# A change to a kernel

A Trainium2 kernel in raw Bass. Each change is traced through the code before it is run; then its result is given, and at the end why.

## The kernel

This version passes the check below. Parts that the changes do not touch are left out, as marked.

~~~python
from contextlib import ExitStack
import concourse.bass as bass
from concourse import mybir
F32 = mybir.dt.float32
F32R = mybir.dt.float32r
ALU = mybir.AluOpType
ACT = mybir.ActivationFunctionType
P = 128
KT = 2
D = KT * P
GB = 4
COLS = GB * P
# ... lines 13 to 28 left out
def wait(engine, semaphore, count):
    if not isinstance(count, int) or count > 0:
        engine.wait_ge(semaphore, count)
def rounded_parts(engine, chain, high, low, value):
    sem, n = chain
    engine.tensor_copy(high, value).then_inc(sem, 1)
    engine.wait_ge(sem, n + 1)
    engine.tensor_tensor(low, value, high.bitcast(F32), ALU.subtract).then_inc(sem, 1)
    return sem, n + 2
def transform_weights_and_rows(nc, taps, tap_dft, xT, conv1_wT, bn1, identity, row_dft, weights_f, spectra):
    with ExitStack() as ctx:
        def sb(name, shape, dt=F32):
            return ctx.enter_context(nc.sbuf_tensor("tr_" + name, shape, dt))
        def sem(name):
            return ctx.enter_context(nc.semaphore("tr_" + name))
        def bank(name):
            return ctx.enter_context(nc.psum_tensor("tr_" + name, [P, COLS], F32))
# ... lines 46 to 56 left out
        tp = [sb(f"taps_parts_{i}", [STACK, COLS], F32R) for i in range(2)]
# ... lines 58 to 67 left out
        w_raw, dft_raw, ident, all_ones, diag, tdft_raw = views
# ... lines 69 to 102 left out
        def _(sp):
            for dst, src in ((w_raw, conv1_wT), (bn[:, 0:4], bn1), (dft_raw, row_dft), (ident, identity),
# ... lines 105 to 134 left out
        def _(pool):
# ... lines 136 to 140 left out
            for n, (to, of, other, op) in enumerate(((3, 3, 4, ALU.add), (3, 3, 5, ALU.pow), (0, 0, 3, ALU.mult),
                                                     (2, 2, 0, ALU.mult), (1, 1, 2, ALU.subtract))):
# ... lines 143 to 147 left out
            def step(q, j, t):
                pool.wait_ge(s_xh, q + 1)
                pool.tensor_tensor(xp[j % 2][1][:], x[j % 2][:], xp[j % 2][0][:].bitcast(F32), ALU.subtract).then_inc(s_xl, 1)
            pairs(pool, step)
        @block.scalar
        def _(act):
            def x_high(q, j, t):
# ... lines 155 to 157 left out
                act.activation(xp[j % 2][0][:], x[j % 2][:], ACT.Copy).then_inc(s_xh, 1)
            def taps_high(q, j, t):
                act.wait_ge(s_t[j % 2], 48 * (2 * t + j // 2 + 1))
                for half in range(2):
                    if later(q, 1):
                        act.wait_ge(s_tm, 2 * (q - 1) + half + 1)
                    act.activation(tp[half][:], raw[j % 2][:, half * COLS:(half + 1) * COLS], ACT.Copy).then_inc(s_th, 1)
# ... lines 165 to 167 left out
            def step(q, j, t):
# ... lines 169 to 176 left out
                for half in range(2):
                    act.wait_ge(s_tm, 2 * q + half + 1)
                    act.activation(spectrum[j % 2][:, half * COLS:(half + 1) * COLS], t_banks[half][0:ROWS, :], ACT.Copy).then_inc(s_te, 1)
# ... lines 180 to 183 left out
        def _(dve):
            dve.wait_ge(s_pool, 3)
            dve.wait_ge(s_bn, 5)
            for n in range(2):
                for k in range(KT):
                    at_ = n * D + k * P
                    dve.tensor_scalar(diag[:, at_:at_ + P], ident, bn[:, n, k:k + 1], None, ALU.mult).then_inc(s_diag, 1)
# ... lines 191 to 197 left out
            for k in range(KT):
                dve.tensor_tensor(w_raw[:, k], w_raw[:, k], b_bank[:, 0:D], ALU.mult).then_inc(s_w, 1)
            dve.tensor_copy(bias[:], b_bank[0:64, D:2 * D]).then_inc(s_w, 1)
            dve.wait_ge(s_w, 9)
            dve.tensor_tensor(bias[32:64, :], b_bank[32:64, D:2 * D], bias[32:64, :].bitcast(F32), ALU.subtract).then_inc(s_w, 1)
            chain = rounded_parts(dve, (s_w, 10), w[0][:], w[1][:], w_raw)
            assert chain[1] == SETUP
            def taps_low(q, j, half):
                dve.wait_ge(s_th, 2 * q + half + 1)
                cols = slice(half * COLS, (half + 1) * COLS)
                dve.tensor_tensor(tp[half][64:STACK, :], raw[j % 2][64:STACK, cols],
                                  tp[half][64:STACK, :].bitcast(F32), ALU.subtract).then_inc(s_tl, 1)
            def spectrum_of(q, j, k):
                dve.wait_ge(s_f, KT * q + k + 1)
                dve.tensor_scalar(spectra[:, k, :, :, bass.ts(q, 2)].rearrange("p r w b -> p b w r"),
                                  f_banks[k][:, 0:2 * WINDOWS * ROWS].rearrange("p (b w r) -> p b w r", b=2, w=WINDOWS),
                                  1.0, None, ALU.mult).then_inc(s_e, 1)
            def step(q, j, t):
                dve.wait_ge(s_hh, q + 1)
                dve.scalar_tensor_tensor(hp[j % 2][1][:].rearrange("p b d -> p (b d)"), c_banks[j % 2][:], 0.0,
                                         hp[j % 2][0][:].rearrange("p b d -> p (b d)").bitcast(F32),
                                         ALU.max, ALU.subtract).then_inc(s_hl, 1)
# ... lines 220 to 231 left out
        def _(pe):
            pe.wait_ge(s_diag, 4)
            for n in range(4):
                mm = nc.tensor.matmul(b_bank[:, n * P:(n + 1) * P], all_ones, diag[:, n * P:(n + 1) * P], start=True, stop=True)
            mm.then_inc(s_bc, 1)
            def conv1(q, j):
# ... lines 238 to 241 left out
                for b in range(2):
# ... lines 243 to 248 left out
                    mm = nc.tensor.matmul(to, ones[:], bias[:], start=False, stop=True)
                mm.then_inc(s_c, 1)
            def dft_of(q, j):
# ... lines 252 to 254 left out
                for k in range(KT):
                    if later(q, 1):
                        pe.wait_ge(s_e, KT * (q - 1) + k + 1)
                    for b in range(2):
                        for n, (l, r) in enumerate(((0, 0), (0, 1), (1, 0))):
                            mm = nc.tensor.matmul(f_banks[k][:, b * size:(b + 1) * size],
                                                  hp[i][l][:, b, k * P:(k + 1) * P], dft[r][:], start=n == 0, stop=n == 2)
                    mm.then_inc(s_f, 1)
# ... lines 263 to 276 left out
def multiply_spectra(nc, spectra, weights_f, products_f):
    with ExitStack() as ctx:
        def sb(name, shape, dt=F32):
            return ctx.enter_context(nc.sbuf_tensor("ms_" + name, shape, dt))
        def sem(name):
            return ctx.enter_context(nc.semaphore("ms_" + name))
# ... lines 283 to 326 left out
        def _(pool):
            def step(f, i, t):
                pool.wait_ge(s_wh, f + 1)
                pool.tensor_tensor(w[i][1][:], w_raw[i][:], w[i][0][:].bitcast(F32), ALU.subtract).then_inc(s_wl, 1)
            frequencies(pool, step)
        @block.scalar
        def _(act):
            def high(f, i, t):
# ... lines 335 to 337 left out
                act.activation(w[i][0][:], w_raw[i][:], ACT.Copy).then_inc(s_wh, 1)
            high(0, 0, 0)
            def step(f, i, t):
                if not (isinstance(f, int) and f + 1 >= FREQS):
                    high(f + 1, 1 - i, t + i)
                for v in range(WINDOWS):
                    act.wait_ge(s_mm, WINDOWS * f + v + 1)
                    wait(act, s_y, 2 * (WINDOWS * f + v))
                    act.activation(b_copy[:], b_banks[v][:], ACT.Copy).then_inc(s_b, 1)
            frequencies(act, step)
        @block.vector
        def _(dve):
            def split(f, v, i):
# ... lines 351 to 354 left out
                dve.tensor_scalar(h[v][0][:], source, 1.0, None, ALU.mult).then_inc(s_hh, 1)
                dve.wait_ge(s_hh, n + 1)
                dve.tensor_tensor(h[v][1][:], source, h[v][0][:].bitcast(F32), ALU.subtract).then_inc(s_hl, 1)
            for v in range(WINDOWS):
                split(0, v, 0)
            def step(f, i, t):
                for v in range(WINDOWS):
# ... lines 362 to 370 left out
                    else:
                        dve.tensor_tensor(y[v][:, 0, :], a_banks[v][:, 0, :], b_copy[:, 1, :], ALU.subtract).then_inc(s_y, 1)
# ... lines 373 to 375 left out
        def _(pe):
            def step(f, i, t):
                pe.wait_ge(s_wl, f + 1)
                for v in range(WINDOWS):
# ... lines 380 to 382 left out
                    for r, bank in ((0, a_banks[v]), (1, b_banks[v])):
                        n = 0
                        for a, b in ((0, 0), (0, 1), (1, 0)):
                            for k in range(KT):
                                mm = nc.tensor.matmul(bank[:], h[v][a][:, k, r, :], w[i][b][:, k], start=n == 0, stop=n == 5)
                                n += 1
                    mm.then_inc(s_mm, 1)
            frequencies(pe, step)
def gated_layer_and_graph_layer(nc, xT, adjT, products_f, inverse_dft, bn2, w_seT, w_msgT, w_ihT, w_hhT, w_l1, se_bias,
                                msg_bias, gate_bias, l1_bias, identity, out):
    with ExitStack() as ctx:
        def sb(name, shape, dt=F32):
            return ctx.enter_context(nc.sbuf_tensor("gl_" + name, shape, dt))
        def sem(name):
            return ctx.enter_context(nc.semaphore("gl_" + name))
        def bank(name):
            return ctx.enter_context(nc.psum_tensor("gl_" + name, [P, COLS], F32))
        def pair(name, shape):
            return [sb(f"{name}_{part}", shape, F32R) for part in ("high", "low")]
        w_se = pair("w_se", [P, KT, SE_ROWS])
        w_msg = pair("w_msg", [P, KT, D])
        w_ih = pair("w_ih", [P, 2 * KT, 3 * D])
        w_hh = pair("w_hh", [P, KT, 3 * D])
        w_1 = pair("w_1", [P, KT, D])
        spectra_in = sb("spectra_in", [ROWS, 4 * WINDOWS, D])
        ident = sb("ident", [P, P])
        bse = sb("se_bias_rows", [P, 1])
        bmsg_raw = sb("bmsg_raw", [P, D])
        bmsg = sb("bmsg", [2 * 32, D], F32R)
        ones_raw = sb("ones_raw2", [2 * 32, P])
        ones = sb("ones_rows2", [2 * 32, P], F32R)
        inv_raw = sb("inverse_raw", [ROWS, WINDOWS, P])
        inv = pair("inverse", [ROWS, WINDOWS, P])
        bn_raw = sb("bn2_raw", [P, 4, KT])
        bl1 = sb("bl1", [P, D])
        bg_raw = sb("bg_raw", [P, 8, KT])
# ... lines 419 to 424 stand in the diff
        yf = [spectra_in[:, 0:2 * WINDOWS], spectra_in[:, 2 * WINDOWS:]]
        yfp = pair("yf", [ROWS, 2 * WINDOWS, D])
        xc = sb("xc", [P, KT, COLS])
        xcp = [pair(f"xc{i}", [P, KT, COLS]) for i in range(2)]
        adj = sb("adj", [P, COLS])
        adj_o = sb("adj_o", [P, COLS])
        adjp = pair("adj", [P, COLS])
        se = sb("se", [P, COLS])
        left = sb("left", [P, COLS])
        right = sb("right", [P, COLS])
        e = sb("e", [P, COLS])
        a = sb("a", [P, COLS])
        ap = pair("a", [P, COLS])
        msgp = pair("msg", [P, KT, COLS])
        nmpp = [pair(f"nmp{i}", [P, KT, COLS]) for i in range(2)]
        r = sb("r", [P, KT, COLS])
        z = sb("zg", [P, KT, COLS])
        n = sb("n", [P, KT, COLS])
        u = sb("u", [P, KT, COLS])
        stats = sb("stats", [P, 2, GB, 6])
        moments = sb("moments", [P, 2, GB, 2])
# ... lines 446 to 452 stand in the diff
        def flat(t):
            return t[:].rearrange("p a b -> p (a b)")[:, 0:3 * D]
        def tile_rows(src, k=None):
            return src.rearrange("(k p) m -> p k m", p=P) if k is None else src[k * P:(k + 1) * P, :]
        first_weights = [([p[:] for p in w_msg], res[:, 0:KT, :], tile_rows(w_msgT)),
                         ([p[:] for p in w_se], e[:, 0:KT * SE_ROWS].rearrange("p (k m) -> p k m", k=KT), tile_rows(w_seT))]
        gate_weights = [([p[:, k, :] for p in w_hh], flat(t), tile_rows(w_hhT, k)) for k, t in enumerate((x2, y))]
        gate_weights += [([p[:, k, :] for p in w_ih], flat(t), tile_rows(w_ihT, k)) for k, t in enumerate((r, z, n, u))]
        gate_weights += [([p[:] for p in w_1], res[:, KT:2 * KT, :], tile_rows(w_l1))]
        all_weights = first_weights + gate_weights
        gate_banks = [bank(f"gate_{i}") for i in range(3)]
        work = [bank(f"work_{i}") for i in range(5)]
        s_load = [sem(f"weights_loaded_{j}") for j in range(len(all_weights))]
        s_wh = sem("weight_high")
# ... lines 467 to 472 stand in the diff
        s_yf = [sem(f"spectra_loaded_{j}") for j in range(2)]
        s_ones = sem("ones_written")
        s_bn = sem("bn2_chain")
        s_adj = sem("adj_loaded")
        s_adjo = sem("adj_o_loaded")
        names = {}
# ... lines 479 to 488 stand in the diff
        block = ctx.enter_context(nc.Block())
        def steps(engine, step):
            def at(g, i):
                def has(k):
                    return 0 <= k < GROUPS
                step(g, i, g // 2, has(g), has(g + 1), has(g - 1), has(g - 2))
            for g in (-1, 0, 1):
                at(g, g % 2)
            with engine.Fori(1, GROUPS // 2 - 1) as t:
                for i in range(2):
                    step(2 * t + i, i, t, True, True, True, True)
            for g in range(GROUPS - 2, GROUPS + 2):
                at(g, g % 2)
        @block.sync
        def _(sp):
            def load_x(g, i):
                sp.dma_start(x[1 - i][:], xT[g + 1].rearrange("k p c -> p k c")).then_inc(s_x[1 - i], 16)
            load_x(-1, 1)
            for j, (_, stage, src) in enumerate(first_weights):
                sp.dma_start(stage, src).then_inc(s_load[j], 16)
            for dst, src in ((ident, identity), (bse, se_bias), (bmsg_raw, msg_bias), (bl1, l1_bias),
# ... lines 510 to 512 left out
            def step(g, i, t, now, ahead, behind, last):
                if ahead:
                    for j in range(2):
                        wait(sp, S["yf_low"], 2 * g + j + 1)
                        sp.dma_start(yf[j], products_f[bass.ts(2 * (g + 1) + j, 2)].rearrange("b w f r o -> (f r) (b w) o")).then_inc(s_yf[j], 16)
                    if now:
                        wait(sp, S["u_done"], KT * g)
                        load_x(g, i)
                    wait(sp, S["a"], g + 1)
                    sp.dma_start(adj[:], adjT[g + 1]).then_inc(s_adj, 16)
                if ahead and not now:
                    for j, (_, stage, src) in enumerate(gate_weights, len(first_weights)):
                        sp.dma_start(stage, src).then_inc(s_load[j], 16)
                if behind:
                    wait(sp, S["adj_low"], g - 1)
                    sp.dma_start(adj_o[:], adjT[g - 1]).then_inc(s_adjo, 16)
                if last:
                    sp.wait_ge(S["res"], GB * (g - 1))
                    sp.dma_start(out[bass.ts(g - 2, GB)].rearrange("b n d -> n b d"), res[:]).then_inc(s_out, 16)
            steps(sp, step)
            sp.wait_ge(s_out, 16 * GROUPS)
        @block.gpsimd
        def _(pool):
            pool.memset(ones_raw[:], 0.0).then_inc(s_init, 1)
            pool.memset(left[:], 0.0).then_inc(s_init, 1)
# ... lines 538 to 548 stand in the diff
            def vectors():
                pool.wait_ge(s_vec, 16 * 7)
                chain = [(3, 3, eps[:, 0:KT], ALU.add), (3, 3, minus_half[:, 0:KT], ALU.pow), (0, 0, bn_raw[:, 3], ALU.mult),
                         (2, 2, bn_raw[:, 0], ALU.mult), (1, 1, bn_raw[:, 2], ALU.subtract)]
                for n_done, (to, of, other, op) in enumerate(chain):
                    pool.tensor_tensor(bn_raw[:, to], bn_raw[:, of], other, op).then_inc(s_bn, 1)
                    pool.wait_ge(s_bn, n_done + 1)
                pool.tensor_tensor(bg[:, 0:2, :], bg_raw[:, 0:2, :], bg_raw[:, 3:5, :], ALU.add).then_inc(s_bg, 1)
                pool.tensor_scalar(bg[:, 2, :], bg_raw[:, 2, :], 1.0, None, ALU.mult).then_inc(s_bg, 1)
                pool.tensor_scalar(bg[:, 3, :], bg_raw[:, 5, :], 1.0, None, ALU.mult).then_inc(s_bg, 1)
                pool.wait_ge(s_bg, 3)
                pool.tensor_scalar(bg[:, 0:2, :], bg[:, 0:2, :], 0.5, None, ALU.mult).then_inc(s_bg, 1)
                pool.wait_ge(s_bg, 4)
            def step(g, i, t, now, ahead, behind, last):
                if behind:
                    pool.wait_ge(S["moments"], GB * g)
                    pool.tensor_tensor(rstd[:, 0, :], moments[:, 0, :, 1], eps[:], ALU.add).then_inc(S["var"], 1)
                    pool.wait_ge(S["var"], g)
                    pool.tensor_tensor(rstd[:, 0, :], rstd[:, 0, :], minus_half[:], ALU.pow).then_inc(S["rstd"], 1)
                if ahead:
                    pool.wait_ge(S["x_high"], g + 2)
                    wait(pool, S["pe_z"], KT * g)
                    pool.tensor_tensor(xp[1 - i][1][:], x[1 - i][:], xp[1 - i][0][:].bitcast(F32), ALU.subtract).then_inc(S["x_low"], 1)
                if ahead and not now:
                    vectors()
                if last:
                    pool.wait_ge(S["ymoments"], GB * (g - 1))
                    pool.tensor_tensor(rstd[:, 1, :], moments[:, 1, :, 1], eps[:], ALU.add).then_inc(S["yvar"], 1)
                    pool.wait_ge(S["yvar"], g - 1)
                    pool.tensor_tensor(rstd[:, 1, :], rstd[:, 1, :], minus_half[:], ALU.pow).then_inc(S["yrstd"], 1)
                if behind:
                    pool.wait_ge(S["x2"], GB * g)
                    wait(pool, S["y"], 2 * (g - 1))
                    for b in range(GB):
                        pool.tensor_tensor(x2b[:, b, :], x2[:, b, :], bl1[:], ALU.add).then_inc(S["x2b"], 1)
                if ahead:
                    pool.wait_ge(S["se"], g + 2)
                    wait(pool, S["pe_dist"], g + 1)
                    pool.tensor_tensor(left[0:SE, :], se[0:SE, :], se[0:SE, :], ALU.add).then_inc(S["left"], 1)
                    pool.tensor_scalar(right[0:SE, :], se[0:SE, :], 1.0, None, ALU.mult).then_inc(S["right"], 1)
                    pool.wait_ge(S["right"], 2 * (g + 1) + 1)
                    pool.tensor_tensor(right[64:64 + SE, :], se[64:64 + SE, :], se[64:64 + SE, :], ALU.mult).then_inc(S["right"], 1)
                    pool.wait_ge(S["right"], 2 * (g + 2))
                if behind:
                    pool.wait_ge(S["adj_high"], g)
                    pool.tensor_tensor(adjp[1][:], adj_o[:], adjp[0][:].bitcast(F32), ALU.subtract).then_inc(S["adj_low"], 1)
                if ahead:
                    pool.wait_ge(S["xc_high"], g + 2)
                    pool.tensor_tensor(xcp[1 - i][1][:], xc[:], xcp[1 - i][0][:].bitcast(F32), ALU.subtract).then_inc(S["xc_low"], 1)
            steps(pool, step)
        @block.scalar
# ... lines 600 to 606 stand in the diff
                def gate_tanh(k):
                    act.wait_ge(S["pe_r"], KT * g + k + 1)
                    if k == 0:
                        wait(act, S["n_done"], KT * g)
                    act.activation(r[:, k, :], gate_banks[k][:], ACT.Tanh, bias=bg[:, 0, k:k + 1], scale=0.5).then_inc(S["r_tanh"], 1)
                def spectra_high(j):
                    act.wait_ge(s_yf[j], 16 * (g + 2))
                    wait(act, S["pe_yf"], 2 * (g + 1) + j)
                    act.activation(yfp[0][:], yf[j], ACT.Copy).then_inc(S["yf_high"], 1)
                def conv_nodes(j):
                    act.wait_ge(S["pe_yf"], 2 * (g + 1) + j + 1)
                    act.activation(xc[:, j, :], work[j][:], ACT.Copy).then_inc(S["conv_nodes"], 1)
                def candidate(k):
                    act.wait_ge(S["n_in"], KT * g + k + 1)
                    if k == 0:
                        wait(act, S["nx"], KT * g)
                    act.activation(n[:, k, :], r[:, k, :], ACT.Tanh, bias=bg[:, 2, k:k + 1]).then_inc(S["n_done"], 1)
                def z_tanh(k):
                    act.wait_ge(S["pe_z"], KT * g + k + 1)
                    if k == 0:
                        wait(act, S["zdiff"], KT * g)
                    act.activation(z[:, k, :], gate_banks[0 if k == 0 else 2][:], ACT.Tanh, bias=bg[:, 1, k:k + 1], scale=0.5).then_inc(S["z_tanh"], 1)
                if now:
                    gate_tanh(0)
                if ahead:
# ... lines 632 to 646 stand in the diff
                    act.wait_ge(S["pe_se"], g + 2)
                    wait(act, S["left"], 2 * (g + 1))
                    wait(act, S["right"], 2 * (g + 1))
                    act.activation(se[0:SE_ROWS, :], work[2][0:SE_ROWS, :], ACT.Identity, bias=bse[0:SE_ROWS, :]).then_inc(S["se"], 1)
                    for h in range(2):
                        act.wait_ge(S["pe_msg"], g + 2)
                        wait(act, S["pe_nmp"], g + 1)
                        act.activation(msgp[0][:, h, :], work[h][:], ACT.Relu).then_inc(S["msg_high"], 1)
                if now:
                    gate_tanh(1)
                if ahead:
                    wait(act, S["xc_low"], g + 1)
                    conv_nodes(0)
                    spectra_high(1)
                    act.wait_ge(S["pe_dist"], g + 2)
                    act.activation(e[:], work[2][:], ACT.Exp).then_inc(S["e"], 1)
                if ahead and not now:
                    weights_high(len(first_weights), len(all_weights))
                    act.wait_ge(s_bg, 4)
                    act.wait_ge(s_bn, 5)
                if behind:
# ... lines 668 to 676 stand in the diff
                    candidate(1)
                if ahead:
                    for k in range(KT):
                        act.wait_ge(S["xc_sum"], KT * (g + 1) + k + 1)
                        act.activation(xc[:, k, :], xc[:, k, :], ACT.Relu, bias=bn_raw[:, 1, k:k + 1]).then_inc(S["xc"], 1)
                    act.wait_ge(S["xc"], KT * (g + 2))
                    wait(act, S["pe_z"], KT * g)
                    act.activation(xcp[1 - i][0][:], xc[:], ACT.Copy).then_inc(S["xc_high"], 1)
                    for k in range(KT):
                        act.wait_ge(S["pe_nmp"], g + 2)
                        act.activation(nmpp[1 - i][0][:, k, :], work[3 + k][:], ACT.Copy).then_inc(S["nmp_high"], 1)
                if now:
                    z_tanh(1)
            steps(act, step)
        @block.vector
        def _(dve):
            def weights_low(start, stop):
                for j in range(start, stop):
                    parts, stage, _ = all_weights[j]
                    dve.wait_ge(s_wh, j + 1)
                    dve.tensor_tensor(parts[1], stage, parts[0].bitcast(F32), ALU.subtract).then_inc(s_wl, 1)
# ... lines 698 to 701 left out
            dve.tensor_copy(ones[:], ones_raw[:]).then_inc(s_small, 1)
            dve.tensor_copy(bmsg[:], bmsg_raw[0:64, :]).then_inc(s_small, 1)
            dve.wait_ge(s_small, 4)
            dve.tensor_tensor(bmsg[32:64, :], bmsg_raw[32:64, :], bmsg[32:64, :].bitcast(F32), ALU.subtract).then_inc(s_small, 1)
            def step(g, i, t, now, ahead, behind, last):
                gate_hn = (1, 2)
                gate_in = (2, 0)
                def reset_and_sum(k):
                    dve.wait_ge(S["r_tanh"], KT * g + k + 1)
                    dve.tensor_scalar(r[:, k, :], r[:, k, :], 0.5, 0.5, ALU.mult, ALU.add).then_inc(S["r_done"], 1)
                    dve.wait_ge(S["r_done"], KT * g + k + 1)
                    dve.wait_ge(S["pe_hn"], KT * g + k + 1)
                    dve.scalar_tensor_tensor(r[:, k, :], gate_banks[gate_hn[k]][:], bg[:, 3, k:k + 1], r[:, k, :], ALU.add, ALU.mult).then_inc(S["rn"], 1)
                    dve.wait_ge(S["rn"], KT * g + k + 1)
                    dve.wait_ge(S["pe_in"], KT * g + k + 1)
                    dve.tensor_tensor(r[:, k, :], gate_banks[gate_in[k]][:], r[:, k, :], ALU.add).then_inc(S["n_in"], 1)
                def spectra_low(j):
                    dve.wait_ge(S["yf_high"], 2 * (g + 1) + j + 1)
                    dve.tensor_tensor(yfp[1][:], yf[j], yfp[0][:].bitcast(F32), ALU.subtract).then_inc(S["yf_low"], 1)
                def blend(k, group, i):
# ... lines 722 to 727 stand in the diff
                    dve.tensor_scalar(z[:, k, :], z[:, k, :], 0.5, 0.5, ALU.mult, ALU.add).then_inc(S["z_done"], 1)
                    dve.wait_ge(S["z_done"], KT * group + k + 1)
                    dve.wait_ge(S["diff"], KT * group + k + 1)
                    dve.tensor_tensor(u[:, k, :], z[:, k, :], u[:, k, :], ALU.mult).then_inc(S["zdiff"], 1)
                    dve.wait_ge(S["zdiff"], KT * group + k + 1)
                    dve.wait_ge(S["nx"], KT * group + k + 1)
                    dve.tensor_tensor(u[:, k, :], u[:, k, :], n[:, k, :], ALU.add).then_inc(S["u_done"], 1)
                def norm_stats(which, source, stats_sem, moments_sem, group):
                    for b in range(GB):
                        dve.bn_stats(stats[:, which, b, :], source(b)).then_inc(S[stats_sem], 1)
                    dve.wait_ge(S[stats_sem], GB * (group + 1))
                    dve.memset(carrier[:], 0.0)
                    for b in range(GB):
                        dve.bn_aggr(moments[:, which, b, :], stats[:, which, b, :]).then_inc(S[moments_sem], 1)
                if last:
                    dve.wait_ge(S["pe_out"], g - 1)
                    wait(dve, S["x2b"], GB * (g - 1))
                    wait(dve, S["res"], GB * (g - 2))
                    for h in range(2):
                        dve.tensor_tensor(y[:, 2 * h:2 * h + 2, :].rearrange("p b d -> p (b d)"), work[h][:],
                                          x2b[:, 2 * h:2 * h + 2, :].rearrange("p b d -> p (b d)"), ALU.add).then_inc(S["y"], 1)
                    dve.wait_ge(S["y"], 2 * (g - 1))
                    norm_stats(1, lambda b: y[:, b, :], "ystats", "ymoments", g - 2)
                if behind:
                    dve.wait_ge(S["pe_uT"], g)
                    norm_stats(0, lambda b: work[b // 2][:, (b % 2) * D:(b % 2 + 1) * D], "stats", "moments", g - 1)
# ... lines 754 to 761 stand in the diff
                                          moments[:, 0, b, 0:1], rstd[:, 0, b:b + 1], ALU.subtract, ALU.mult).then_inc(S["x2"], 1)
                if last:
                    dve.wait_ge(S["yrstd"], g - 1)
                    wait(dve, s_out, 16 * (g - 2))
                    for b in range(GB):
                        dve.tensor_scalar(res[:, b, :], y[:, b, :], moments[:, 1, b, 0:1], rstd[:, 1, b:b + 1],
# ... lines 768 to 777 stand in the diff
                    wait(dve, S["pe_dist"], g + 1)
                    dve.scalar_tensor_tensor(left[32:32 + SE, :], se[32:32 + SE, :], -1.0, se[32:32 + SE, :], ALU.mult, ALU.mult).then_inc(S["left"], 1)
                    for h in range(2):
                        dve.wait_ge(S["msg_high"], KT * (g + 1) + h + 1)
                        dve.scalar_tensor_tensor(msgp[1][:, h, :], work[h][:], 0.0, msgp[0][:, h, :].bitcast(F32), ALU.max, ALU.subtract).then_inc(S["msg_low"], 1)
                if ahead:
                    spectra_low(1)
                    dve.wait_ge(S["e"], g + 2)
                    dve.wait_ge(s_adj, 16 * (g + 2))
                    dve.tensor_tensor(a[:], e[:], adj[:], ALU.mult).then_inc(S["a"], 1)
                    dve.wait_ge(S["a"], g + 2)
                    dve.tensor_copy(ap[0][:], a[:]).then_inc(S["a_high"], 1)
# ... lines 790 to 803 stand in the diff
                    dve.wait_ge(S["pe_convT"], g + 2)
                    dve.wait_ge(S["x_high"], g + 2)
                    for k in range(KT):
                        dve.scalar_tensor_tensor(xc[:, k, :], work[k][:], bn_raw[:, 0, k:k + 1], x[1 - i][:, k, :], ALU.mult, ALU.add).then_inc(S["xc_sum"], 1)
                    for k in range(KT):
                        dve.wait_ge(S["nmp_high"], KT * (g + 1) + k + 1)
                        dve.tensor_tensor(nmpp[1 - i][1][:, k, :], work[3 + k][:], nmpp[1 - i][0][:, k, :].bitcast(F32), ALU.subtract).then_inc(S["nmp_low"], 1)
                if now:
                    blend(1, g, i)
            steps(dve, step)
# ... lines 814 to 820 stand in the diff
                    mm = nc.tensor.matmul(out_, l, r_, start=j == 0, stop=j == len(calls) - 1 and not more)
                return mm
            def step(g, i, t, now, ahead, behind, last):
                def weight(w, k, m):
                    return [p[:, k, m * P:(m + 1) * P] for p in w]
                def rows(pair_, k):
                    return [p[:, k, :] for p in pair_]
                def x_terms(m):
                    return [(weight(w_hh, k, m), rows(xp[i], k)) for k in range(KT)]
                def in_terms(m):
                    return ([(weight(w_ih, k, m), rows(xcp[i], k)) for k in range(KT)]
                            + [(weight(w_ih, KT + k, m), rows(nmpp[i], k)) for k in range(KT)])
                def gate_r(k):
                    if k == 0:
                        pe.wait_ge(S["xc_low"], g + 1)
                        pe.wait_ge(S["nmp_low"], KT * (g + 1))
                        wait(pe, S["n_in"], KT * g)
                    else:
                        pe.wait_ge(S["rn"], KT * g + 1)
                    products(gate_banks[k][:], x_terms(k) + in_terms(k)).then_inc(S["pe_r"], 1)
                def gate_n(k):
                    if k == 1:
                        pe.wait_ge(S["n_in"], KT * g + 1)
                    else:
                        wait(pe, S["r_tanh"], KT * g)
                    products(gate_banks[1 + k][:], x_terms(2 * KT + k)).then_inc(S["pe_hn"], 1)
                    if k == 1:
                        pe.wait_ge(S["z_tanh"], KT * g + 1)
                    else:
                        wait(pe, S["z_tanh"], KT * g)
                    products(gate_banks[2 * (1 - k)][:], in_terms(2 * KT + k)).then_inc(S["pe_in"], 1)
                def gate_z(k):
                    if k == 0:
                        pe.wait_ge(S["r_tanh"], KT * g + 1)
                    else:
                        pe.wait_ge(S["rn"], KT * g + 2)
                    products(gate_banks[0 if k == 0 else 2][:], x_terms(KT + k) + in_terms(KT + k)).then_inc(S["pe_z"], 1)
                def transform_back(j):
                    if j == 0:
                        pe.wait_ge(S["msg_low"], KT * (g + 2))
                    pe.wait_ge(S["yf_low"], 2 * (g + 1) + j + 1)
                    spectra = [p[:].rearrange("r (b w) o -> r w b o", w=WINDOWS) for p in yfp]
                    products(work[j][:].rearrange("p (b o) -> p b o", b=2),
                             [([p[:, v, :] for p in inv], [p[:, v] for p in spectra]) for v in range(WINDOWS)]).then_inc(S["pe_yf"], 1)
# ... lines 865 to 871 stand in the diff
                        cols = slice(b * P, (b + 1) * P)
                        mm = products(work[b // 2][:, (b % 2) * D:(b % 2 + 1) * D],
                                      [([p[:, cols] for p in adjp], [p[:, b, :] for p in supp])])
                    mm.then_inc(S["pe_out"], 1)
                if now:
                    gate_r(0)
                if behind:
                    pe.wait_ge(S["u_done"], KT * g)
                    if last:
                        pe.wait_ge(S["y"], 2 * (g - 1))
                    elif now:
                        pe.wait_ge(S["xc_sum"], KT * (g + 1))
                    for b in range(GB):
                        for k in range(KT):
                            at = (b % 2) * D + k * P
                            mm = nc.tensor.transpose(work[b // 2][:, at:at + P], u[:, k, b * P:(b + 1) * P], ident[:])
                    mm.then_inc(S["pe_uT"], 1)
# ... lines 889 to 902 stand in the diff
                    wait(pe, S["e"], g + 1)
# ... lines 904 to 910 stand in the diff
                        products(to, [([p[:, k, b * P:(b + 1) * P] for p in xn], [p[:, k, :] for p in w_msg]) for k in range(KT)], more=True)
                        mm = nc.tensor.matmul(to, ones[:], bmsg[:], start=False, stop=True)
                    mm.then_inc(S["pe_msg"], 1)
                if now:
                    gate_r(1)
                if ahead:
                    transform_back(0)
                    pe.wait_ge(S["left"], 2 * (g + 2))
                    pe.wait_ge(S["right"], 2 * (g + 2))
                    for b in range(GB):
# ... lines 921 to 931 stand in the diff
                if now:
                    gate_n(1)
                if ahead:
                    pe.wait_ge(S["conv_nodes"], 2 * (g + 2))
                    for k in range(KT):
                        for b in range(GB):
                            at = (b % 2) * D + k * P
                            mm = nc.tensor.transpose(work[k][:, b * P:(b + 1) * P], xc[:, b // 2, at:at + P], ident[:])
                    mm.then_inc(S["pe_convT"], 1)
# ... lines 941 to 947 stand in the diff
                            d0 = (b % 2) * D + k * P
                            mm = products(work[3 + k][:, cols],
                                          [([p[:, b // 2, d0:d0 + P] for p in msgp], [p[:, cols] for p in ap])])
                    mm.then_inc(S["pe_nmp"], 1)
                if now:
                    gate_z(1)
            steps(pe, step)
def _fourier_constants():
    import numpy as np
    def waves(at, sign):
        angle = 2 * np.pi * ((at[:, None] * np.arange(FREQS)) % WINDOW) / WINDOW
        both = np.stack([np.cos(angle), sign * np.sin(angle)], axis=2)
        both[:, 0, 1] = np.cos(np.pi * at)
        return both.reshape(len(at), ROWS)
    taps = waves(np.arange(TAPS), 1)
    bits = taps.astype(np.float32).view(np.uint32) & np.uint32(0xFFFFF000)
    high = bits.view(np.float32)
    tap_dft = np.zeros((STACK, ROWS), np.float32)
    tap_dft[0:TAPS] = high
    tap_dft[64:64 + TAPS] = high
# ... lines 968 to 980 left out
def _layouts(inputs):
# ... lines 982 to 997 left out
    return {
        "xT": x.reshape(GROUPS, GB, P, KT, P).transpose(0, 3, 4, 1, 2).reshape(GROUPS, KT, P, COLS),
        "adjT": adj.reshape(GROUPS, GB, P, P).transpose(0, 3, 1, 2).reshape(GROUPS, P, COLS),
# ... lines 1001 to 1016 left out
def kernel(**inputs):
# ... lines 1018 to 1024 left out
    out = nc.dram_tensor("out", (GROUPS * GB, P, D), F32, kind="ExternalOutput").ap()
    weights_f = nc.dram_tensor("weights_f", (ROWS, D * D), F32, kind="Internal").ap()
    products_f = nc.dram_tensor("products_f", (GROUPS * GB, WINDOWS, FREQS, 2, D), F32, kind="Internal").ap()
# ... lines 1028 to 1036 left out
~~~

## The check

Each version is built for the chip and then run in the instruction-level simulator with its race detector on. The run must end, and the outputs must be finite and agree with the reference within bounds. A version can fail by a data race, a semaphore race, a deadlock, NaN or inf, wrong values, a read of memory that it has not written, or a refusal by the build. The simulator fills memory that was never written with NaN and refuses most reads of bytes that still belong to an earlier tile. The race detector takes semaphore waits and drains, with what follows from them, as order. Queue order serves between TensorE's matmuls and transposes, except in the row-tile case below; on another engine it does not order a compute instruction's write after an earlier compute instruction's read, whatever the distance. It also counts as data races, when nothing orders them, two engines on one PSUM bank and 32-partition quadrant, reads included; two matmuls from different row tiles of one tiling mode into one bank and quadrant; and two Pool instructions in which different Q7 cores both read or both write the same 16 partitions, the cores being counted from each operand's start partition. A wait on an engine's compute instruction covers its earlier compute instructions. Most reads of SBUF or PSUM bytes last written under another tensor's name are refused, padding included.

## Change 1, to the kernel above

~~~diff
--- before.py
+++ after.py
@@ -419,6 +419,7 @@
         bg = sb("bg", [P, 4, KT])
         minus_half = sb("minus_half2", [P, GB])
         eps = sb("eps", [P, GB])
+        mean_matrix = sb("mean_matrix", [P, P])
         carrier = sb("wait_carrier", [P, 1])
         x = [sb(f"x_{i}", [P, KT, COLS]) for i in range(2)]
         xp = [pair(f"x{i}", [P, KT, COLS]) for i in range(2)]
@@ -446,7 +447,7 @@
         rstd = sb("rstd", [P, 2, GB])
         x2 = sb("x2", [P, GB, D])
         x2b = sb("x2b", [P, GB, D])
-        x2p = pair("x2", [P, KT, COLS])
+        up = pair("u", [P, KT, COLS])
         supp = pair("sup", [P, GB, D])
         y = sb("y2", [P, GB, D])
         res = sb("res", [P, GB, D])
@@ -467,6 +468,8 @@
         s_small = sem("small_constants_split")
         s_vec = sem("vectors_loaded")
         s_wl = sem("weight_low")
+        s_mean = sem("w_1_mean")
+        s_centred = sem("w_1_centred")
         s_init = sem("constants_ready")
         s_bg = sem("gate_bias_chain")
         s_x = [sem(f"x_loaded_{i}") for i in range(2)]
@@ -479,10 +482,10 @@
         for name in ("x_high", "x_low", "yf_high", "yf_low", "xc_sum", "xc", "xc_high", "xc_low", "se", "left", "right", "e", "a", "a_high",
                      "a_low", "adj_high", "adj_low", "msg_high", "msg_low", "nmp_high", "nmp_low",
                      "r_tanh", "r_done", "z_tanh", "z_done", "rn", "n_in", "n_done", "diff", "zdiff", "nx",
-                     "u_done", "stats", "moments", "var", "rstd", "x2", "x2b", "x2T_high", "x2T_low",
+                     "u_done", "stats", "moments", "var", "rstd", "x2", "x2b", "u_high", "u_low",
                      "sup_high", "sup_low", "y", "ystats", "ymoments", "yvar", "yrstd", "res",
                      "pe_se", "pe_msg", "pe_dist", "pe_nmp", "pe_r", "pe_hn", "pe_in", "pe_z",
-                     "pe_yf", "conv_nodes", "pe_convT", "pe_uT", "pe_x2T", "pe_sup", "pe_out"):
+                     "pe_yf", "conv_nodes", "pe_convT", "pe_uT", "pe_sup", "pe_out"):
             names[name] = sem("q_" + name)
         S = names
         s_out = sem("out_stored")
@@ -538,11 +541,12 @@
             pool.memset(right[:], 0.0).then_inc(s_init, 1)
             pool.memset(minus_half[:], -0.5).then_inc(s_init, 1)
             pool.memset(eps[:], EPS).then_inc(s_init, 1)
-            pool.wait_ge(s_init, 5)
+            pool.memset(mean_matrix[:], 1.0 / D).then_inc(s_init, 1)
+            pool.wait_ge(s_init, 6)
             pool.memset(left[64:64 + SE, :], -1.0).then_inc(s_init, 1)
-            pool.wait_ge(s_init, 6)
+            pool.wait_ge(s_init, 7)
             pool.memset(right[32:32 + SE, :], 1.0).then_inc(s_init, 1)
-            pool.wait_ge(s_init, 7)
+            pool.wait_ge(s_init, 8)
             for r in range(2):
                 pool.memset(ones_raw[32 * r:32 * r + 1, :], 1.0).then_inc(s_ones, 1)
                 pool.wait_ge(s_ones, r + 1)
@@ -600,7 +604,10 @@
         def _(act):
             def weights_high(start, stop):
                 for j in range(start, stop):
-                    act.wait_ge(s_load[j], 16)
+                    if j == len(all_weights) - 1:
+                        act.wait_ge(s_centred, KT)
+                    else:
+                        act.wait_ge(s_load[j], 16)
                     act.activation(all_weights[j][0][0], all_weights[j][1], ACT.Copy).then_inc(s_wh, 1)
             weights_high(0, len(first_weights))
             def step(g, i, t, now, ahead, behind, last):
@@ -632,15 +639,15 @@
                     act.wait_ge(s_x[1 - i], 16 * (t + 1 + i))
                     wait(act, S["pe_z"], KT * g)
                     act.activation(xp[1 - i][0][:], x[1 - i][:], ACT.Copy).then_inc(S["x_high"], 1)
+                if behind:
+                    act.wait_ge(S["u_done"], KT * g)
+                    wait(act, S["pe_sup"], g - 1)
+                    act.activation(up[0][:], u[:], ACT.Copy).then_inc(S["u_high"], 1)
                 if now:
                     candidate(0)
                     z_tanh(0)
                 if ahead:
                     spectra_high(0)
-                if behind:
-                    for k in range(KT):
-                        act.wait_ge(S["pe_x2T"], g)
-                        act.activation(x2p[0][:, k, :], work[3 + k][:], ACT.Copy).then_inc(S["x2T_high"], 1)
                 if ahead:
                     if not now:
                         act.wait_ge(s_vec, 16 * 7)
@@ -668,9 +675,11 @@
                     act.wait_ge(s_adjo, 16 * g)
                     wait(act, S["pe_out"], g - 1)
                     act.activation(adjp[0][:], adj_o[:], ACT.Copy).then_inc(S["adj_high"], 1)
-                    for h in range(2):
-                        act.wait_ge(S["pe_sup"], g)
-                        act.activation(supp[0][:, 2 * h:2 * h + 2, :].rearrange("p b d -> p (b d)"), work[3 + h][:], ACT.Copy).then_inc(S["sup_high"], 1)
+                    act.wait_ge(S["pe_sup"], g)
+                    act.wait_ge(S["rstd"], g)
+                    for b in range(GB):
+                        act.activation(supp[0][:, b, :], work[3 + b // 2][:, (b % 2) * D:(b % 2 + 1) * D], ACT.Identity,
+                                       scale=rstd[:, 0, b:b + 1]).then_inc(S["sup_high"], 1)
                 if ahead:
                     conv_nodes(1)
                 if now:
@@ -722,6 +731,7 @@
                     dve.wait_ge(S["n_done"], KT * group + k + 1)
                     if k == 0:
                         wait(dve, S["pe_uT"], group)
+                        wait(dve, S["u_low"], group)
                     dve.tensor_tensor(u[:, k, :], x[i][:, k, :], n[:, k, :], ALU.subtract).then_inc(S["diff"], 1)
                     dve.tensor_tensor(n[:, k, :], x[i][:, k, :], n[:, k, :], ALU.add).then_inc(S["nx"], 1)
                     dve.wait_ge(S["z_tanh"], KT * group + k + 1)
@@ -754,8 +764,9 @@
                 if now:
                     reset_and_sum(0)
                 if behind:
+                    dve.wait_ge(S["u_high"], g)
+                    dve.tensor_tensor(up[1][:], u[:], up[0][:].bitcast(F32), ALU.subtract).then_inc(S["u_low"], 1)
                     dve.wait_ge(S["rstd"], g)
-                    wait(dve, S["pe_x2T"], g - 1)
                     wait(dve, S["x2b"], GB * (g - 1))
                     for b in range(GB):
                         dve.tensor_scalar(x2[:, b, :], work[b // 2][:, (b % 2) * D:(b % 2 + 1) * D],
@@ -768,10 +779,6 @@
                                           ALU.subtract, ALU.mult).then_inc(S["res"], 1)
                 if now:
                     blend(0, g, i)
-                if behind:
-                    for k in range(KT):
-                        dve.wait_ge(S["x2T_high"], KT * (g - 1) + k + 1)
-                        dve.tensor_tensor(x2p[1][:, k, :], work[3 + k][:], x2p[0][:, k, :].bitcast(F32), ALU.subtract).then_inc(S["x2T_low"], 1)
                 if ahead:
                     spectra_low(0)
                     dve.wait_ge(S["se"], g + 2)
@@ -790,14 +797,18 @@
                     dve.wait_ge(S["a_high"], g + 2)
                     dve.tensor_tensor(ap[1][:], a[:], ap[0][:].bitcast(F32), ALU.subtract).then_inc(S["a_low"], 1)
                 if ahead and not now:
+                    dve.wait_ge(s_mean, 1)
+                    for k in range(KT):
+                        dve.tensor_tensor(all_weights[-1][1][:, k], all_weights[-1][1][:, k], gate_banks[1][:, 0:D], ALU.subtract).then_inc(s_centred, 1)
                     weights_low(len(first_weights), len(all_weights))
                     dve.wait_ge(s_wl, len(all_weights))
                     dve.wait_ge(s_bn, 5)
                 if behind:
-                    for h in range(2):
-                        dve.wait_ge(S["sup_high"], KT * (g - 1) + h + 1)
-                        dve.tensor_tensor(supp[1][:, 2 * h:2 * h + 2, :].rearrange("p b d -> p (b d)"), work[3 + h][:],
-                                          supp[0][:, 2 * h:2 * h + 2, :].rearrange("p b d -> p (b d)").bitcast(F32), ALU.subtract).then_inc(S["sup_low"], 1)
+                    for b in range(GB):
+                        dve.wait_ge(S["sup_high"], GB * (g - 1) + b + 1)
+                        dve.scalar_tensor_tensor(supp[1][:, b, :], work[3 + b // 2][:, (b % 2) * D:(b % 2 + 1) * D],
+                                                 rstd[:, 0, b:b + 1], supp[0][:, b, :].bitcast(F32),
+                                                 ALU.mult, ALU.subtract).then_inc(S["sup_low"], 1)
                 if now:
                     reset_and_sum(1)
                 if ahead:
@@ -814,7 +825,7 @@
         @block.tensor
         def _(pe):
             pe.wait_ge(s_wl, len(first_weights))
-            pe.wait_ge(s_init, 7)
+            pe.wait_ge(s_init, 8)
             def products(out_, pairs, more=False):
                 calls = [c for l, r_ in pairs for c in ((l[0], r_[0]), (l[0], r_[1]), (l[1], r_[0]))]
                 for j, (l, r_) in enumerate(calls):
@@ -865,7 +876,7 @@
                 if isinstance(g, int) and g == 0:
                     pe.wait_ge(s_wl, len(all_weights))
                 if last:
-                    pe.wait_ge(S["sup_low"], KT * (g - 1))
+                    pe.wait_ge(S["sup_low"], GB * (g - 1))
                     pe.wait_ge(S["adj_low"], g - 1)
                     wait(pe, S["xc_sum"], KT * (min(g + 1, GROUPS) if isinstance(g, int) else g + 1))
                     for b in range(GB):
@@ -889,14 +900,6 @@
                 if now:
                     gate_n(0)
                     gate_z(0)
-                if behind:
-                    pe.wait_ge(S["x2"], GB * g)
-                    if now:
-                        pe.wait_ge(S["nmp_low"], KT * (g + 1))
-                    for k in range(KT):
-                        for b in range(GB):
-                            mm = nc.tensor.transpose(work[3 + k][:, b * P:(b + 1) * P], x2[:, b, k * P:(k + 1) * P], ident[:])
-                    mm.then_inc(S["pe_x2T"], 1)
                 if ahead:
                     xn = xp[1 - i]
                     pe.wait_ge(S["x_low"], g + 2)
@@ -904,7 +907,9 @@
                     products(work[2][0:SE_ROWS, :], [([p[:, k, :] for p in w_se], rows(xn, k)) for k in range(KT)]).then_inc(S["pe_se"], 1)
                     if not now:
                         pe.wait_ge(s_small, 5)
-                    if not behind:
+                    if behind:
+                        pe.wait_ge(S["x2"], GB * g)
+                    else:
                         wait(pe, S["xc_sum"], KT * (g + 1))
                     for b in range(GB):
                         to = work[b // 2][:, (b % 2) * D:(b % 2 + 1) * D]
@@ -921,11 +926,16 @@
                         cols = slice(b * P, (b + 1) * P)
                         mm = nc.tensor.matmul(work[2][:, cols], left[0:SE_ROWS, cols], right[0:SE_ROWS, cols], start=True, stop=True)
                     mm.then_inc(S["pe_dist"], 1)
+                if ahead and not now:
+                    pe.wait_ge(s_load[-1], 16)
+                    for k in range(KT):
+                        mm = nc.tensor.matmul(gate_banks[1][:, 0:D], mean_matrix[:], all_weights[-1][1][:, k], start=k == 0, stop=k == KT - 1)
+                    mm.then_inc(s_mean, 1)
                 if behind:
-                    pe.wait_ge(S["x2T_low"], KT * g)
+                    pe.wait_ge(S["u_low"], g)
                     for b in range(GB):
                         mm = products(work[3 + b // 2][:, (b % 2) * D:(b % 2 + 1) * D],
-                                      [([p[:, k, b * P:(b + 1) * P] for p in x2p], [p[:, k, :] for p in w_1]) for k in range(KT)])
+                                      [([p[:, k, b * P:(b + 1) * P] for p in up], [p[:, k, :] for p in w_1]) for k in range(KT)])
                     mm.then_inc(S["pe_sup"], 1)
                 if ahead:
                     transform_back(1)
@@ -941,7 +951,7 @@
                     pe.wait_ge(S["a_low"], g + 2)
                     pe.wait_ge(S["msg_low"], KT * (g + 2))
                     if behind:
-                        pe.wait_ge(S["sup_low"], KT * g)
+                        pe.wait_ge(S["sup_low"], GB * g)
                     for k in range(KT):
                         for b in range(GB):
                             cols = slice(b * P, (b + 1) * P)
~~~

### Trace

1. The hunks in order.
- SBUF `mean_matrix` [P, P], fp32, is added.
- Pair `x2p` becomes `up`, same shape.
- Semaphores `s_mean`, `s_centred`, `u_high`, `u_low` are added; `x2T_high`, `x2T_low`, `pe_x2T` go.
- Pool memsets `mean_matrix` to 1/D; the `s_init` counts rise by one.
- ACT `weights_high` waits on `s_centred` for the last weight.
- ACT copies `u` into `up[0]`; the `x2p[0]` copies go.
- ACT writes `supp[0]` per graph from `work[3 + b // 2]`, scaled by `rstd[:, 0, b:b + 1]`.
- DVE `blend` waits on `u_low`.
- DVE writes `up[1]`; the `pe_x2T` wait goes.
- The DVE `x2p[1]` block goes.
- DVE subtracts `gate_banks[1][:, 0:D]` from the staged `w_1`.
- DVE writes `supp[1]` per graph, scaled by `rstd`.
- PE waits `s_init` 8; `sup_low` counts change from KT to GB.
- The PE transposes of `x2` into `work[3 + k]` go, with their waits on `x2` and `nmp_low`.
- The message matmuls wait on `x2` when `behind`.
- PE adds the mean matmuls into `gate_banks[1]`; the support matmuls read `up`.

2. Constants and algebra. Pool issues five old memsets plus the new one, waits for 6, then reaches 7 and 8. PE's wait for 8 covers `mean_matrix`. The two mean matmuls sum 256 rows of `w_1` times 1/256, giving each column's mean on all 128 partitions. Then (u − mean(u))·rstd·W equals rstd·(u·Wc) for column-centred Wc. `rstd` is per node, and nodes are the partitions of the support output, so a [P, 1] scale fits. `u[:, k, b * P:(b + 1) * P]` has features on partitions, the layout `x2p` had. The arithmetic agrees.

3. Setup chain at g = −1. Could it cycle? PE waits `s_load[-1]`, issued by SP in the same step after waits on `yf_low` 0 at most and `a` 0. DVE waits `s_mean` 1 after `a_low`, and increments `s_centred` twice. ACT waits `s_centred` 2 after `e`. PE reaches the mean matmuls after `pe_dist`, needing nothing later. No cycle forms. The next PE write to `gate_banks[1]` is at g = 0, behind `pe.wait_ge(s_wl, len(all_weights))`, which covers DVE's subtractions. `res` is rewritten only at g = 2 by DVE, long after.

4. `up` and `u`. ACT at step g waits `u_done` 2g, and `pe_sup` g − 1, which covers PE's last read of `up[0]`. DVE's previous read of `up[0]` precedes `u_low` g − 1, which that `pe_sup` follows. DVE's write of `up[1]` waits `u_high` g, so it inherits both. `blend(0)` waits `u_low` g before overwriting `u`. ACT's earlier `gate_tanh(0)` needs `pe_r`, which needs nothing from `u_high`. These close.

5. `work[0]`, `work[1]`. DVE's `x2` instructions read them; PE's message matmuls now wait `x2` GB·g directly. In steps without `ahead`, the next writer is `pe_out` of step g + 1, which waits `sup_low` GB·g, issued on DVE after `x2` of step g. The hazard is covered.

6. `work[3]`, `work[4]` lost `pe.wait_ge(S["nmp_low"], KT * (g + 1))`. Are the support matmuls of step g still ordered after the `nmp` reads of step g − 1? With `now`, `gate_r(0)` carries the same wait on `nmp_low` earlier in PE's step. At g = GROUPS, step g − 1 had no `ahead`; the last `nmp_low` was awaited in that step's `gate_r(0)`. Its `sup_low` reads are awaited by the `last` block, GB·(g − 1). That is enough.

7. ACT and DVE on those banks during the support split. Before the change, h selected a whole bank: DVE read `work[3 + h]` after `sup_high` h, while ACT moved to the other bank. Now, at g = 1:
- ACT b = 0 reads `work[3][:, 0:256]`, `sup_high` becomes 1.
- ACT b = 1 reads `work[3][:, 256:512]`, `sup_high` becomes 2. No wait stands between these in `for b in range(GB)`.
- DVE b = 0 waits `GB * (g - 1) + b + 1` = 1, then reads `work[3][:, 0:256]` on all 128 partitions.

Is DVE b = 0 ordered after ACT b = 1 by anything else? DVE's earlier waits in the step on ACT semaphores are `u_high`, `n_done`, `z_tanh`, `yf_high`, `msg_high` and `e`; all are issued by ACT before the support block. Its waits on PE (`pe_out`, `pe_uT`, `pe_hn`, `pe_in`), on Pool (`rstd`) and on `s_adj` precede `pe_sup` g or do not depend on it, and ACT b = 1 follows `pe_sup` g. In the other direction, ACT b = 1 waits on no `sup_low`. The two reads are unordered. `work[3]` is [P, 512] fp32, one 2 KiB bank. The Trainium skill, page "PSUM — Partial Sum Buffer", states that two engines on one bank and quadrant collide, a ScalarE read with a VectorE read included, even at disjoint columns. The check counts exactly this as a data race. The same pair recurs with ACT b = 3 against DVE b = 2 on `work[4]`: wait value 3, while b = 3 makes 4. At a middle g = 5, DVE waits 17 while ACT's second read makes 18; at g = GROUPS the pattern is unchanged. The missing order does not depend on the schedule.

8. `rstd[:, 0]` has new readers. Pool rewrites it at step g + 1 after `moments` GB·(g + 1), which DVE issues after its `sup_low` instructions of step g; those waited on `sup_high` up to GB·g. A wait on an engine's compute instruction covers its earlier compute instructions, so both new readers are finished. ACT waits `rstd` g; DVE waited on it before `x2`.

9. Dropped orders on `x2`, `x2b`, `supp`. DVE rewrites `x2` after `x2b` GB·(g − 1); PE no longer reads it. ACT's `wait(act, S["pe_out"], g - 1)` precedes the `supp[0]` writes, and `supp[1]` follows through `sup_high`. Both stand.

10. Build. `scalar_tensor_tensor` takes one PSUM tensor, one SBUF pointer scalar and one SBUF tensor, all from partition 0, which is legal. The centring has one PSUM input. The mean matmul is fp32 with 256 output columns inside one bank. SBUF grows 512 bytes per partition; the total cannot be formed because `SE_ROWS` and `WINDOWS` are left out. Semaphores rise by a net one.

11. Weighing. Step g = −1 and step 0 contain no `behind` block, and their new accesses close in steps 2 and 3. The first fault met is at g = 1: ACT's read of `work[3][:, 256:512]` and DVE's read of `work[3][:, 0:256]`, with only `sup_high` ≥ 1 between them. It is structural and present on every schedule. A refusal for space remains a small unquantified risk. The forecast is a data race by PSUM bank conflict.

Verdict before the run: it fails with a data race (chance of passing: 4 in 100).

### Result

The version failed with a data race.

~~~text
PsumBankConflict: PSUM bank conflict (core 0): DVE READ(gl_work_3) and the earlier Activation READ(gl_work_3) both use PSUM bank 6, partitions 0-31, and nothing orders them: the earlier instruction is Activation instruction #563 and engine DVE is only synchronized with Activation instructions through #562.
Prior Instruction I-2474 : ACT Activation out=[dt.float32r@gl_sup_high_set+256:[[1024, 128], [1, 256]]] in=[dt.float32@gl_work_3_set+256:[[512, 128], [1, 256]], 0, dt.float32@gl_rstd_set+1:[[8, 128], [1, 1]], 0] func=ActivationFunctionType.Identity  update:S[gl_q_sup_high]++1
Current Instruction I-2959 : DVE TensorScalarPtr wait:S[gl_q_sup_high]>=1 out=[dt.float32r@gl_sup_low_set:[[1024, 128], [1, 256]]] in=[dt.float32@gl_work_3_set:[[512, 128], [1, 256]], dt.float32@gl_rstd_set:[[8, 128], [1, 1]], dt.float32@gl_sup_high_set:[[1024, 128], [1, 256]]] op0=AluOpType.mult reverse0=False op1=AluOpType.subtract reverse1=False apply_transpose=False is_tensor_scalar_addr=False is_scalar_tensor_tensor=True is_tensor_tensor_scan=False negate_second_output=False  update:S[gl_q_sup_low]++1
~~~

## Trying a fix

Step 7 found it: DVE I-2959, released by `sup_high` >= 1, reads `gl_work_3` columns 0-255 while Activation I-2474 (#563, b = 1, offset +256) reads the same bank 6; DVE is synchronized only through #562. Both graphs of a bank must be awaited, likewise on `work[4]`.

~~~diff
--- before.py
+++ after.py
@@ -806,5 +806,5 @@
                 if behind:
                     for b in range(GB):
-                        dve.wait_ge(S["sup_high"], GB * (g - 1) + b + 1)
+                        dve.wait_ge(S["sup_high"], GB * (g - 1) + 2 * (b // 2) + 2)
                         dve.scalar_tensor_tensor(supp[1][:, b, :], work[3 + b // 2][:, (b % 2) * D:(b % 2 + 1) * D],
                                                  rstd[:, 0, b:b + 1], supp[0][:, b, :].bitcast(F32),
~~~

DVE now waits for 2, 2, 4, 4 above `GB * (g - 1)`, so both ACT reads of a bank finish before DVE enters it; ACT meanwhile reads only the other bank. No cycle arises: ACT's four reads wait on `pe_sup` and `rstd`, never on this step's `sup_low`. Uncounted increments follow counted ones on ACT. The tile space is unchanged. The remaining risk is a later fault or a value error that the first race hid. Chance of passing: 88 in 100.

The patched version passed the check.

The pass confirms the cause: DVE now enters each bank after both of ACT's reads there; the patched version was not run on a chip. It gives up only the overlap within a bank. `then_inc(S["sup_high"], 1)` on odd b alone, with counts by bank, is another place (not run). "ACT meanwhile reads only the other bank" is too narrow: `conv_nodes(1)` follows, reading `work[1]`.

## Why change 1 failed

The check decides it: unordered accesses of two engines to one bank and quadrant are a race, reads included. Before, ACT took a whole bank per h, so wait h + 1 covered its entire use. A run on a chip would be harmed when the reads overlap (not run): the Trainium skill, "PSUM — Partial Sum Buffer", reports an error status and mostly wrong data for such ScalarE and VectorE reads.

The trace in hindsight. Step 7 decided it. Its lists of waits are incomplete: the list of DVE's earlier waits on ACT semaphores, ending "`msg_high` and `e`", omits `r_tanh`, awaited in `reset_and_sum(0)`, and `se`, awaited after `spectra_low(0)`; those activations also precede the support block. The list of its other waits omits `pe_dist`, `x2b`, `yrstd` and `s_out`; none of the awaited increments follows ACT's b = 1 read of the same step, so the finding holds. The second pair, on `work[4]`, was not reported (not run separately); the patched version's wait for all four increments orders it. Step 10 left the SBUF total open because shapes were left out; the build succeeded, which settles space and operand legality. The patched version's pass supports the algebra of step 2.

To carry over. When the work of two engines on one PSUM bank is cut into pieces smaller than the bank, check that every access of one engine is ordered, before or after, against every access of the other in the same bank and 32-partition quadrant, reads and disjoint columns included. A wait for the piece consumed need not cover the rest.
